# Quantisation of the feed-forward activations through int8 tiles instead of magic-number rounding and clipping, with the buffers and semaphores around it

A Trainium2 kernel in raw Bass, reviewed for correctness before it was run.

## The reference

~~~python
import numpy as np
import jax
import jax.numpy as jnp
def _softmax(x, axis=-1):
    return jax.nn.softmax(x, axis=axis)
def _gelu(x):
    return jax.nn.gelu(x, approximate=True)
def _silu(x):
    return jax.nn.silu(x)
def _sigmoid(x):
    return jax.nn.sigmoid(x)
def _layernorm(x, axis=-1, eps=1e-05):
    m = jnp.mean(x, axis=axis, keepdims=True)
    v = jnp.var(x, axis=axis, keepdims=True)
    return (x - m) / jnp.sqrt(v + eps)
def _scatter_add(tgt, idx, src, axis=0):
    return tgt.at[idx].add(src)
def _segment_sum(src, seg, n):
    return jax.ops.segment_sum(src, seg, n)
kernel_name = 'mk_flamingo_gated_d1_seqx_r4_4389c5'
def setup_inputs(seed: int=0):
    np.random.seed(seed)
    _w = jnp.asarray
    def _rec_inputs():
        import jax
        import jax.numpy as jnp
        _rk = jax.random.key(seed)
        x = 7.22e-05 + 1 * jax.random.normal(jax.random.fold_in(_rk, 1), (8, 256, 256), jnp.float32)
        _lenS = 256 - jax.random.randint(jax.random.fold_in(_rk, 7), (8,), 0, max(1, 256 // 4) + 1, jnp.int32)
        _lenS2 = 256 - jax.random.randint(jax.random.fold_in(_rk, 8), (8,), 0, max(1, 256 // 4) + 1, jnp.int32)
        _ctx_1024P = jax.random.normal(jax.random.fold_in(_rk, 11), (8, 16, 256), jnp.float32)
        _ctx_1024c = jax.random.dirichlet(jax.random.fold_in(_rk, 511), 0.3 * jnp.ones((16,), jnp.float32), (8, 256))
        _ctx_1024t = jnp.einsum('bsk,bkd->bsd', _ctx_1024c, _ctx_1024P)
        _ctx_1024t = _ctx_1024t * jax.lax.rsqrt(jnp.mean(jnp.square(_ctx_1024t)) + 1e-12) * 0.953939
        ctx_1024 = 4.13588e-05 + 0.999923 * (_ctx_1024t + 0.3 * jax.random.normal(jax.random.fold_in(_rk, 611), (8, 256, 256), jnp.float32))
        _validS = jnp.arange(256)[None, :] < _lenS[:, None]
        _validS2 = jnp.arange(256)[None, :] < _lenS2[:, None]
        _causal = jnp.tril(jnp.ones((256, 256), dtype=bool))
        mask_BxS2_bf1 = jnp.ones((8, 256), dtype=bool)
        mask_BxSxS2_bf1 = jnp.ones((8, 256, 256), dtype=bool)
        _g = jax.random.normal(jax.random.fold_in(_rk, 9001), (2, 1), jnp.float32)
        _g = jnp.sign(_g) * jnp.maximum(jnp.abs(_g), 1.0) + (_g == 0) * 1.0
        g_xattn = _g[0]
        g_ffn = _g[1]
        return (x, ctx_1024, mask_BxS2_bf1, mask_BxSxS2_bf1, g_xattn, g_ffn)
    x, ctx_1024, mask_BxS2_bf1, mask_BxSxS2_bf1, g_xattn, g_ffn = _rec_inputs()
    def _L0_xattn_setup():
        import jax, jax.numpy as jnp
        import numpy as np
        N, L, E, H = (4, 512, 256, 16)
        D = E // H
        key = jax.random.key(seed)
        ks = jax.random.split(key, 8)
        s = 1.0 / np.sqrt(E)
        return {'Q': jax.random.normal(ks[0], (N, L, E), jnp.float32), 'K': jax.random.normal(ks[1], (N, L, E), jnp.float32), 'V': jax.random.normal(ks[2], (N, L, E), jnp.float32), 'Wq': jax.random.normal(ks[3], (E, E), jnp.float32) * s, 'Wk': jax.random.normal(ks[4], (E, E), jnp.float32) * s, 'Wv': jax.random.normal(ks[5], (E, E), jnp.float32) * s, 'Wo': jax.random.normal(ks[6], (E, E), jnp.float32) * s, 'bo': jax.random.normal(ks[7], (E,), jnp.float32) * s, 'padding_mask': jnp.ones((N, L), dtype=bool), 'attention_mask': jnp.ones((N, L, L), dtype=bool)}
    _L0_xattn_all = _L0_xattn_setup()
    _L0_xattn_in = {k: v for k, v in _L0_xattn_all.items() if k in ('Wq', 'Wk', 'Wv', 'Wo', 'bo')}
    del _L0_xattn_all
    def _L0_ffn_setup():
        import jax, jax.numpy as jnp
        import numpy as np
        QMAX = 127.0
        def _ste_round(v):
            return v + jax.lax.stop_gradient(jnp.round(v) - v)
        def _act_fake_quant(x, clip_factor):
            scale = jax.nn.sigmoid(clip_factor) * jnp.max(jnp.abs(x)) / QMAX
            return jnp.clip(_ste_round(x / scale), -QMAX - 1.0, QMAX) * scale
        def _weight_fake_quant(w):
            scale = jnp.max(jnp.abs(w), axis=1, keepdims=True) / QMAX
            return jnp.clip(_ste_round(w / scale), -QMAX - 1.0, QMAX) * scale
        key = jax.random.key(seed)
        k1, k2, k3, k4 = jax.random.split(key, 4)
        B, S, H, I = (8, 2048, 256, 704)
        return {'x': jax.random.normal(k1, (B, S, H), dtype=jnp.float32), 'clip_x': jnp.full((1,), 4.0, dtype=jnp.float32), 'clip_down': jnp.full((1,), 4.0, dtype=jnp.float32), 'w_gate': jax.random.normal(k2, (I, H), dtype=jnp.float32) * 0.02, 'w_up': jax.random.normal(k3, (I, H), dtype=jnp.float32) * 0.02, 'w_down': jax.random.normal(k4, (H, I), dtype=jnp.float32) * 0.02}
    _L0_ffn_all = _L0_ffn_setup()
    _L0_ffn_in = {k: v for k, v in _L0_ffn_all.items() if k in ('clip_x', 'clip_down', 'w_gate', 'w_up', 'w_down')}
    del _L0_ffn_all
    return {'x': x, 'ctx_1024': ctx_1024, 'mask_BxS2_bf1': mask_BxS2_bf1, 'mask_BxSxS2_bf1': mask_BxSxS2_bf1, 'g_xattn': g_xattn, 'g_ffn': g_ffn, 'L0_xattn_Wq': _L0_xattn_in['Wq'], 'L0_xattn_Wk': _L0_xattn_in['Wk'], 'L0_xattn_Wv': _L0_xattn_in['Wv'], 'L0_xattn_Wo': _L0_xattn_in['Wo'], 'L0_xattn_bo': _L0_xattn_in['bo'], 'L0_ffn_clip_x': _L0_ffn_in['clip_x'], 'L0_ffn_clip_down': _L0_ffn_in['clip_down'], 'L0_ffn_w_gate': _L0_ffn_in['w_gate'], 'L0_ffn_w_up': _L0_ffn_in['w_up'], 'L0_ffn_w_down': _L0_ffn_in['w_down']}
def reference(x, ctx_1024, mask_BxS2_bf1, mask_BxSxS2_bf1, g_xattn, g_ffn, L0_xattn_Wq, L0_xattn_Wk, L0_xattn_Wv, L0_xattn_Wo, L0_xattn_bo, L0_ffn_clip_x, L0_ffn_clip_down, L0_ffn_w_gate, L0_ffn_w_up, L0_ffn_w_down):
    import jax
    import jax.numpy as jnp
    def _L0_xattn_ref(Q, K, V, Wq, Wk, Wv, Wo, bo, padding_mask, attention_mask):
        import jax, jax.numpy as jnp
        import numpy as np
        N, L, E, H = (4, 512, 256, 16)
        D = E // H
        n, lq, e = Q.shape
        q = jnp.einsum('nle,fe->nlf', Q, Wq).reshape(n, lq, H, D).transpose(0, 2, 1, 3)
        k = jnp.einsum('nle,fe->nlf', K, Wk).reshape(n, -1, H, D).transpose(0, 2, 1, 3)
        v = jnp.einsum('nle,fe->nlf', V, Wv).reshape(n, -1, H, D).transpose(0, 2, 1, 3)
        attn = jnp.einsum('nhqd,nhkd->nhqk', q, k) / jnp.sqrt(jnp.asarray(D, q.dtype))
        neg_inf = jnp.asarray(-jnp.inf, attn.dtype)
        attn = jnp.where(padding_mask[:, None, :, None], attn, neg_inf)
        attn = jnp.where(attention_mask[:, None], attn, neg_inf)
        p = jax.nn.softmax(attn, axis=-1)
        out = jnp.einsum('nhqk,nhkd->nhqd', p, v)
        out = out.transpose(0, 2, 1, 3).reshape(n, lq, e)
        return jnp.einsum('nle,fe->nlf', out, Wo) + bo
    def _L0_ffn_ref(x, clip_x, clip_down, w_gate, w_up, w_down):
        import jax, jax.numpy as jnp
        import numpy as np
        QMAX = 127.0
        def _ste_round(v):
            return v + jax.lax.stop_gradient(jnp.round(v) - v)
        def _act_fake_quant(x, clip_factor):
            scale = jax.nn.sigmoid(clip_factor) * jnp.max(jnp.abs(x)) / QMAX
            return jnp.clip(_ste_round(x / scale), -QMAX - 1.0, QMAX) * scale
        def _weight_fake_quant(w):
            scale = jnp.max(jnp.abs(w), axis=1, keepdims=True) / QMAX
            return jnp.clip(_ste_round(w / scale), -QMAX - 1.0, QMAX) * scale
        xq = _act_fake_quant(x, clip_x[0])
        gate = jnp.einsum('bsh,ih->bsi', xq, _weight_fake_quant(w_gate))
        up = jnp.einsum('bsh,ih->bsi', xq, _weight_fake_quant(w_up))
        h = _act_fake_quant(jax.nn.silu(gate) * up, clip_down[0])
        return jnp.einsum('bsi,hi->bsh', h, _weight_fake_quant(w_down))
    x = x + jnp.tanh(g_xattn[0]) * _L0_xattn_ref(_layernorm(x, axis=-1), ctx_1024, ctx_1024, L0_xattn_Wq, L0_xattn_Wk, L0_xattn_Wv, L0_xattn_Wo, L0_xattn_bo, mask_BxS2_bf1, mask_BxSxS2_bf1)
    x = x + jnp.tanh(g_ffn[0]) * _L0_ffn_ref(_layernorm(x, axis=-1), L0_ffn_clip_x, L0_ffn_clip_down, L0_ffn_w_gate, L0_ffn_w_up, L0_ffn_w_down)
    return x
_drawn_inputs = setup_inputs
def setup_inputs(seed=0):
    import zlib
    import numpy as np
    out = dict(_drawn_inputs(seed))
    spreads = {}
    factors = {}
    for name, (base, spread) in spreads.items():
        noise = np.random.default_rng([zlib.crc32(name.encode()), seed]).standard_normal(out[name].shape)
        drawn = base * np.exp(spread * noise) if base else spread * noise
        out[name] = jnp.asarray(drawn.astype(out[name].dtype))
    for name, factor in factors.items():
        out[name] = (out[name] * factor).astype(out[name].dtype)
    return out
~~~

## The kernel before

This version passed the check below.

Parts that the change does not touch are left out, as marked.

~~~python
from contextlib import ExitStack
import concourse.bass as bass
from concourse import mybir
P = 128
ALU = mybir.AluOpType
ACT = mybir.ActivationFunctionType
AX = mybir.AxisListType
F32 = mybir.dt.float32
BF16 = mybir.dt.bfloat16
U8 = mybir.dt.uint8
MAGIC = 12582912.0
QMAX = 127.0
MASKED = 1e30
EPS = 1e-5
class Chain:
    def __init__(self, engine, sem):
        self.engine, self.sem, self.base, self.n = engine, sem, 0, 0
    def then(self, instruction):
        instruction.then_inc(self.sem, 1)
        self.n += 1
        return self.base + self.n
    def wait(self):
        self.engine.wait_ge(self.sem, self.base + self.n)
    def step(self, instruction):
        self.then(instruction)
        self.wait()
    def loop(self, i, per_iteration):
        self.before = self.base + self.n
# ... lines 29 to 33 left out
def flamingo_block(nc, x, ctx_in, mask_rows, mask_full, g_xattn, g_ffn, Wq, Wk, Wv, Wo, bo,
                   clip_x, clip_down, w_gate, w_up, w_down, out):
    B, S, E = x.shape
    I = w_gate.shape[0]
    H = 16
    D = E // H
    EC = E // P
    QC = S // P
    NT = B * QC
    T = B * S
    IC = -(-I // P)
    ILAST = I - (IC - 1) * P
    GROUPS = H // 4
    TERM_GROUPS = ((0, 3, 0), (3, 2, 1), (5, 1, 2))
    HI, MID, LO = (0, 2), (1, 1), (2, 0)
    KR = 6 * D
    KM = KR + 2
    HH = H // 2
    NB = S // 32
    NCH = 4
    CW = T // NCH
    CT = CW // P
    ONTO = 5
    AHEAD = 2
    PE_AT = {"max_tr": 1, ("pv", 1): H + 1, ("out", 1): 2 * H + 3, "next_max_tr": 9, ("pv", 0): 9,
             ("out", 0): H + 11}
    DVE_AT = {("row_max", 0): 3 * H + 12, ("turn", 1): H + 4, ("rec", 1): H + 5, ("back", 1): H + 9,
              ("stats", 0): 2 * H + 12, ("stats", 1): 2 * H + 12, ("turn", 0): 12,
              ("rec", 0): 13, ("means", 0): 2 * H + 13, ("back", 0): H + 3}
    ACT_AT = {"max": 1, ("scaled", 1): 2 * H + 3, "next_max": 9, ("scaled", 0): H + 11}
    PE_LAST = {"max_tr": 1, ("pv", 1): H + 1, ("out", 1): 2 * H + 2, ("out", 0): H + 6, ("out", 2): H + 7, ("pv", 0): 9}
    ACT_LAST = {"max": 1, ("scaled", 1): 2 * H + 2, ("scaled", 0): H + 6, ("scaled", 2): H + 7}
    RING, LAST = ([slot for h in range(H) for slot in (("exp", h), *(what for what, at in places.items() if at % H == h
# ... lines 67 to 69 left out
    POOL_CHUNKS, DVE_CHUNKS = (1, 4), (0, 2, 3, 5)
    SCALE = float(D) ** -0.5
    assert E == 2 * P and S == 2 * P and D == 16 and CW == 512
    scratch = nc.dram_tensor("qk_parts", (B, 10, E, S), BF16).ap()
# ... lines 74 to 76 left out
    with ExitStack() as stack:
        def sb(name, shape, dt=F32):
            return stack.enter_context(nc.sbuf_tensor(name, shape, dt))
        def pb(name, shape, dt=F32):
            return stack.enter_context(nc.psum_tensor(name, shape, dt))
        def sem(name):
            return stack.enter_context(nc.semaphore(name))
# ... lines 84 to 139 left out
        used = [0]
        def part(size, first=False):
            used[0] = size if first else used[0] + size
            assert used[0] <= 8192
# ... lines 144 to 146 left out
        xn_t = part(2 * EC * S).rearrange("p (a n) -> p a n", a=2)
        ctx_t = part(2 * EC * S).rearrange("p (a n) -> p a n", a=2)
        parts = part(2 * 2 * 3 * EC * S // 2).bitcast(BF16).rearrange("p (a w k n) -> p a w k n", a=2, w=2, k=3)
        resid = sb("resid", [P, 2, 2, EC * S])
        turned = part(2 * S, True).rearrange("p (g j r) -> p g j r", g=2, j=NB)
        att = part(S).rearrange("p (j g d) -> p j g d", j=NB, g=2)
        att_t = part(2 * EC * S).rearrange("p (a c s) -> p a c s", a=2, c=EC)
        out_scaled = part(QC * E).rearrange("p (c e) -> p c e", c=QC)
        p_second = part(HH * QC * S).rearrange("p (h c s) -> p h c s", h=HH, c=QC)
        xq = part(2 * CT * E, True).rearrange("p (a t e) -> p a t e", a=2, t=CT)
        xq_b = part(3 * CT * E // 2).bitcast(BF16).rearrange("p (a t e) -> p a t e", a=3, t=CT)
        xq_t = part(EC * T // 2).bitcast(BF16).rearrange("p (c t) -> p c t", c=EC)
        silu = part(3 * CW).rearrange("p (a t) -> p a t", a=3)
        up_scaled = part(CW)
        h_round = wgu_rows[:].rearrange("p g c e -> p (g c e)").rearrange(
            "p (a c t) -> p a c t", a=CT, c=IC)
        hq = part(IC * T // 2, True).bitcast(BF16).rearrange("p (c t) -> p c t", c=IC)
        bank_a = pb("bank_a", [P, 3, 512])
        bank_b = pb("bank_b", [P, 4, 512])
        bank_o = pb("bank_o", [P, 512])
        bank_m = bank_a[:, 2]
        spare = (bank_o, bank_m)
        x_in = [sem(f"x_in{p}") for p in range(2)]
        c_in = [sem(f"c_in{p}") for p in range(2)]
        w_in = [sem(f"w_in{w}") for w in range(4)]
# ... lines 172 to 201 left out
        means_done, hat_done = sem("means_done"), sem("hat_done")
        row_done = sem("row_done")
        rs2_ready, amax_part, amax_spread, scale_ready = (
            sem("rs2_ready"), sem("amax_part"), sem("amax_spread"), sem("scale_ready"))
        poison_sum, x_over_scale, last_hat = sem("poison_sum"), sem("x_over_scale"), sem("last_hat")
        xq_ready, xq_tr, xq_t_ready = sem("xq_ready"), sem("xq_tr"), sem("xq_t_ready")
        pool_h_done, up_copied, pool_x = sem("pool_h_done"), sem("up_copied"), sem("pool_x")
        gate_done, up_done, silu_done, h_done = sem("gate_done"), sem("up_done"), sem("silu_done"), sem("h_done")
        pad_zero, h_scale_ready = sem("pad_zero"), sem("h_scale_ready")
        y_rounded, y_free, hq_ready = sem("y_rounded"), sem("y_free"), sem("hq_ready")
        down_done, y_scaled, x2_stored = sem("down_done"), sem("y_scaled"), sem("x2_stored")
        out_last, summed, row_sum, stored_act = sem("out_last"), sem("summed"), sem("row_sum"), sem("stored_act")
        dve_chain, pool_chain = sem("dve_chain"), sem("pool_chain")
        G, CLIP, TG, EXPC, SIG = (scal[:, n:n + 2] for n in (0, 2, 4, 6, 8))
        AMAX, S_X, INV_X, HMAX, S_H, INV_H, OUT_S, PSUM_, PALL, TMP, TMP2 = (scal[:, n:n + 1] for n in range(10, 21))
        block = stack.enter_context(nc.Block())
        def tiles(b):
            return slice(QC * b, QC * b + QC) if isinstance(b, int) else bass.ds(b * QC, QC)
        def tile(t):
# ... lines 221 to 259 left out
        def up_free(n, c):
            if c in POOL_CHUNKS:
                return up_copied, 2 * n + (c // 3 + 1)
            return product_free(n, c)
        def hats(n):
            return v_all[:, n * CT:(n + 1) * CT].rearrange("p t e -> p (t e)")
        def alone(engine):
# ... lines 267 to 272 left out
        def _(sp):
# ... lines 274 to 287 left out
            for g, w in enumerate((w_gate, w_up)):
                sp.dma_start(wgu_rows[:, g, 0:IC - 1],
                              w[0:(IC - 1) * P].rearrange("(c p) e -> p c e", p=P)).then_inc(ffn_w_in, 16)
                sp.dma_start(wgu_rows[0:ILAST, g, IC - 1], w[(IC - 1) * P:I]).then_inc(ffn_w_in, 16)
            sp.dma_start(wd_rows[:], w_down.rearrange("(c p) i -> p c i", p=P)).then_inc(ffn_w_in, 16)
            x_load(5)
# ... lines 294 to 357 left out
        def _(pool):
# ... lines 359 to 386 left out
            def lo_parts(b, p):
                for w in range(2):
                    pool.wait_ge(mid_done, 2 * b + w + 1)
                    pool.tensor_tensor(parts[:, p, w, LO[w]], resid[:, p, w], parts[:, p, w, MID[w]],
                                       ALU.subtract).then_inc(lo_done, 1)
            def project(b, p, i=None):
                project_rstd(b + 3, 1 - p)
                lo_parts(b, p)
# ... lines 395 to 410 left out
            def v_copy(b, p):
                alone(pool)
                pool.tensor_copy(v_cur[:, p, :, :, 0:D],
                                 v_all[:, tiles(b)].rearrange("p c (h d) -> p c h d", h=H)).then_inc(v_ready, 1)
            def max_split(b, half):
                pool.wait_ge(mf_done, 2 * b + half + 1)
# ... lines 417 to 439 left out
            def scale_heads(b, pair):
# ... lines 441 to 443 left out
                pool.tensor_tensor(att[:].rearrange("p j g d -> p g j d"), turned[:, :, :, 0:D],
                                   rec[:].unsqueeze(3).to_broadcast([P, 2, NB, D]), ALU.mult).then_inc(scaled_done, 1)
            def add_bias(b):
                pool.tensor_tensor(x_rows[:, tiles(b)], x_rows[:, tiles(b)],
# ... lines 448 to 470 left out
            lo_parts(5, 1)
            pool.wait_ge(v_stored, 2)
            pool.wait_ge(consts, 1)
            v_copy(0, 0)
# ... lines 475 to 477 left out
            pool.wait_ge(tg_ready, 1)
            pool.wait_ge(v_stored, B + 1)
            for b in range(B - 1):
                step(b, b % 2)
# ... lines 482 to 488 left out
            hat(B - 3, 1)
            second_rstd(B - 2, 0)
            hat(B - 2, 0)
            second_rstd(B - 1, 1)
            pool.wait_ge(rs2_ready, B + 1)
            pool.wait_ge(pv_done, GROUPS * B)
            pool.memset(h_all[ILAST:P, IC - 1], 0.0).then_inc(pad_zero, 1)
            pool.wait_ge(pad_zero, 2)
            def over_scale(n):
                pool.tensor_scalar(xq[:, n % 2].rearrange("p t e -> p (t e)"), hats(n), INV_X, MAGIC, ALU.mult, ALU.add
                                   ).then_inc(pool_x, 1)
            pool.wait_ge(scale_ready, 1)
            pool.wait_ge(last_hat, 1)
            pool.wait_ge(xq_ready, 2)
            over_scale(2)
            pool.wait_ge(xq_ready, 3)
            over_scale(3)
            for n in range(NCH):
                for m, c in enumerate(POOL_CHUNKS):
                    pool.wait_ge(silu_done, n * IC + c + 4)
                    pool.wait_ge(up_copied, 2 * n + m + 2)
                    pool.tensor_tensor(h_all[:, c, n * CW:(n + 1) * CW], up_scaled[:], silu[:, 1], ALU.mult
                                       ).then_inc(pool_h_done, 1)
            pool.wait_ge(x2_stored, 16 * ONTO)
            for b in range(ONTO):
                pool.wait_ge(y_scaled, b + 5)
                pool.dma_start(out_dram[:, tiles(b)], v_all[:, tiles(b)], accum_op=ALU.add).then_inc(summed, 16)
            for b in range(ONTO, B - 1):
                pool.wait_ge(y_scaled, b + 5)
                pool.tensor_tensor(x_rows[:, tiles(b)], x_rows[:, tiles(b)], v_all[:, tiles(b)], ALU.add
                                   ).then_inc(row_sum, 1)
        @block.scalar
        def _(act):
# ... lines 522 to 536 left out
            def xt_copy(b, p):
                act.wait_ge(xt_done, b + 1)
                act.activation(xn_t[:, p], bank_b[:, p], ACT.Copy).then_inc(xn_t_ready, 1)
            def project(b, p, j, ahead=True, pieces=(0, 0, 0), middle=None, first=None):
                for w, done in enumerate((q_done, k_done)):
                    act.wait_ge(done, b + 1)
                    if w == 0:
                        act.wait_ge(parts_out[p], 16 * j + 16)
                    act.activation(parts[:, p, w, HI[w]], bank_a[:, w], ACT.Copy).then_inc(hi_done, 1)
                    if w == 0:
                        if middle:
# ... lines 548 to 551 left out
                for w in range(2):
                    act.wait_ge(res_done, 2 * b + w + 3)
                    act.activation(parts[:, p, w, MID[w]], resid[:, p, w], ACT.Copy).then_inc(mid_done, 1)
                    if w == 0:
                        act.wait_ge(v_done, b + 1)
                        act.activation(v_all[:, tiles(b)], bank_o[:].rearrange("p (c e) -> p c e", c=QC), ACT.Copy
                                       ).then_inc(v_stored, 1)
                if ahead:
                    xt_copy(b + 2, p)
# ... lines 561 to 568 left out
            def max_copy(b, half, start=False):
# ... lines 570 to 572 left out
                src = bank_m if start and not half else ring_bank(b - 1 + half, "max_tr" if half else "next_max_tr")
                act.activation(max_f[:, half], src[0:HH, 0:S], ACT.Copy).then_inc(mf_done, 1)
            weight_pieces = [(wgu_rows[0:r, g, c], g * IC + c, r) for g in range(2) for c in range(IC)
                             for r in [P if c < IC - 1 else ILAST]]
# ... lines 577 to 592 left out
            act.activation(TG, G, ACT.Tanh).then_inc(tanhs, 1)
            act.activation(EXPC, CLIP, ACT.Exp, scale=-1.0).then_inc(tanhs, 1)
            project(4, 0, 2)
            act.wait_ge(ffn_w_in, 80)
# ... lines 597 to 600 left out
            def exp(b, h):
# ... lines 602 to 604 left out
                act.activation(probabilities(h), ring_bank(b, ("exp", h)).rearrange("p (c s) -> p c s", c=QC), ACT.Exp,
                               scale=SCALE).then_inc(exp_done, 1)
            def scaled_out(b, c, bank):
                act.wait_ge(wo_done, QC * b + c + 1)
                if b:
# ... lines 610 to 613 left out
            def ffn_weights(n):
                act.wait_ge(wq_tr, n + 1)
                bank = bank_b[:, n % 2].bitcast(BF16)
                if n < 6:
                    g, c = n // 3, 2 * (n % 3)
                    w = min(2 * P, I - c * P)
                    act.activation(wgu_t[:, g, :, c * P:c * P + w],
                                   bank[:, 0:2 * EC * P].rearrange("p (k f) -> p k f", k=EC)[:, :, 0:w],
                                   ACT.Copy).then_inc(wq_ready, 1)
                elif n < 9:
                    c = 2 * (n - 6)
                    w = 2 if n < 8 else 1
                    act.activation(wd_t[:, c:c + w], bank[:, 0:w * E].rearrange("p (c e) -> p c e", c=w),
                                   ACT.Copy).then_inc(wq_ready, 1)
                else:
                    act.activation(wd_t[0:ILAST, IC - 1], bank[0:ILAST, 0:E], ACT.Copy).then_inc(wq_ready, 1)
            def other(what, b, of, start=False):
                if what == "max":
# ... lines 632 to 661 left out
            def first_xq_copy(half):
                act.wait_ge(xq_tr, half + 1)
                cols = slice(half * 2 * P, (half + 1) * 2 * P)
                act.activation(xq_t[:, :, cols], spare[half][:].bitcast(BF16).rearrange("p (k t) -> p k t", k=EC)[:, :, cols],
                               ACT.Copy).then_inc(xq_t_ready, 1)
            def xq_copy(n):
                act.wait_ge(xq_tr, n + 2)
                act.activation(xq_t[:, :, bass.ds(n * CW, CW)],
                               bank_m[:].bitcast(BF16).rearrange("p (k t) -> p k t", k=EC), ACT.Copy
                               ).then_inc(xq_t_ready, 1)
            def silus(n, copy=True):
                for c in range(IC):
# ... lines 674 to 676 left out
                    act.wait_ge(*product_free(n, c))
                    act.activation(silu[0:r, c % 3], bank_b[0:r, c % 3], ACT.Silu,
                                   scale=w_scale_x[0:r, c:c + 1]).then_inc(silu_done, 1)
                    if c in POOL_CHUNKS:
                        act.wait_ge(up_done, u + 1)
                        act.activation(up_scaled[:], bank_a[:, 0], ACT.Copy, scale=w_scale_x[:, IC + c:IC + c + 1]
                                       ).then_inc(up_copied, 1)
                    if c == 3 and copy:
                        xq_copy(n + 1)
            act.activation(xq[:, 0, 2:4], v_all[:, 2:4], ACT.Identity, scale=INV_X, bias=magic[:]
                           ).then_inc(x_over_scale, 1)
            first_xq_copy(0)
            first_xq_copy(1)
            with act.Fori(0, NCH - 1) as n:
                silus(n)
            silus(3, copy=False)
            act.wait_ge(h_scale_ready, 1)
            for t in range(1, T // P):
                act.wait_ge(y_free, t + 1)
                act.activation(h_round[:, t % CT], h_all[:, :, t * P:(t + 1) * P], ACT.Identity,
                               scale=INV_H, bias=magic[:]).then_inc(y_rounded, 1)
            act.wait_ge(out_last, 2)
            act.dma_start(out_dram[:, T // P - 1], x_rows[:, T // P - 1]).then_inc(stored_act, 16)
            act.wait_ge(stored_act, 16)
        @block.vector
        def _(dve):
            chain = Chain(dve, dve_chain)
            dve.memset(v_cur[:, :, :, :, D:2 * D], 1.0).then_inc(consts, 1)
            dve.memset(minus_masked[:], -MASKED).then_inc(consts, 1)
            dve.memset(magic[:], MAGIC).then_inc(consts, 1)
            dve.memset(ones_f[:], 1.0).then_inc(consts, 1)
            for s, n in ((res_done, 2), (v_stored, 1), (h_done, 2), (pool_h_done, 1), (up_copied, 1), (y_free, CT), (y_scaled, 4)):
                dve.sem_inc(s, n)
            def stats(b, p, j):
                dve.wait_ge(x_in[p], j * 16 + 16)
                alone(dve)
                for c in range(QC):
                    chain.then(dve.bn_stats(stats1[:, p, c], x_rows[:, tile(b * QC + c)]))
                chain.wait()
                alone(dve)
                for c in range(QC):
# ... lines 718 to 725 left out
            def ctx_copy(b, p):
                dve.wait_ge(ct_done, b + 1)
                dve.tensor_copy(ctx_t[:, p], bank_b[:, 2 + p]).then_inc(ctx_t_ready, 1)
            def maxima(b, p, h, bank):
                dve.wait_ge(a_done, H * b + h + 1)
                dve.tensor_reduce(neg_max[:, p, :, h], bank.rearrange("p (c s) -> p c s", c=QC),
                                  axis=AX.X, op=ALU.max, negate=True).then_inc(max_done, 1)
            def residue(b, p, w):
                dve.wait_ge(hi_done, 2 * b + w + 1)
                dve.tensor_tensor(resid[:, p, w], bank_a[:, w], parts[:, p, w, HI[w]], ALU.subtract
                                  ).then_inc(res_done, 1)
            def project(b, p, j, xs=True, st=True):
                if xs:
# ... lines 739 to 777 left out
            dve.tensor_copy(pad_f[:], pad_u8[:]).then_inc(pad_ready, 1)
            chain.wait()
            dve.tensor_reduce(mask_all[:], mask_sum[:], axis=AX.X, op=ALU.min).then_inc(all_ready, 1)
            project(4, 0, 2)
            dve.wait_ge(full_counted, 1)
            chain.step(dve.tensor_tensor(poison[:], mask_sum[:], bank_m[:, 0:NT], ALU.min))
            dve.tensor_copy(full_rows[:], bank_m[:, NT:NT + 1]).then_inc(full_ready, 1)
            dve.wait_ge(tanhs, 2)
            dve.tensor_scalar(tg_bo[:], tg_bo[:], TG[:, 0:1], None, ALU.mult).then_inc(tg_ready, 1)
            chain.step(dve.tensor_scalar(EXPC, EXPC, 1.0, None, ALU.add))
            chain.then(dve.reciprocal(SIG, EXPC))
            chain.step(dve.reciprocal(poison[:], poison[:]))
            chain.step(dve.tensor_scalar(poison[:], poison[:], 0.0, None, ALU.mult))
            dve.tensor_reduce(PSUM_, poison[:], axis=AX.X, op=ALU.add).then_inc(poison_sum, 1)
            dve.tensor_scalar(gate_x[:], poison[:], TG[:, 0:1], None, ALU.add).then_inc(gate_ready, 1)
            chain.step(dve.tensor_reduce(w_amax[:, 2 * IC:], wd_rows[:], axis=AX.X, op=ALU.max, apply_absolute_value=True))
            chain.step(dve.tensor_scalar(w_scale[:], w_amax[:], 1.0 / QMAX, None, ALU.mult))
            dve.reciprocal(w_inv[:], w_scale[:]).then_inc(w_scaled, 1)
            project(5, 1, 2, st=False)
            def project_and_maxima(b, p, first):
                for w in range(2):
# ... lines 799 to 801 left out
                    dve.tensor_tensor(resid[:, p, w], bank_a[:, w], parts[:, p, w, HI[w]], ALU.subtract
                                      ).then_inc(res_done, 1)
                for h in range(first + 4, first + HH):
                    maxima(0, 0, h, bank_b[:, h % 4])
            project_and_maxima(6, 0, 0)
            project_and_maxima(7, 1, HH)
            def turn(b, pair, g=slice(0, 2)):
                dve.wait_ge(pv_done, GROUPS * b + 2 * pair + g.stop)
                if 2 * b + pair:
                    dve.wait_ge(scaled_done, min(2 * b + pair, 2 * B - 3))
                done = dve.transpose(turned[:, g].rearrange("p g j r -> p (g j r)"), bank_o[:, g.start * S:g.stop * S])
                done.then_inc(turn_done, 1)
            def reciprocals(b, pair, g=slice(0, 2), turns=1, own=False):
                dve.wait_ge(turn_done, 2 * b + pair + turns)
                if not own:
# ... lines 817 to 843 left out
            def row_means(b, p):
                chain.wait()
                if not (isinstance(b, int) and b == 0):
                    dve.wait_ge(hat_done, b)
# ... lines 848 to 855 left out
            def last_row_maxima():
                dve.wait_ge(means_done, B)
                dve.wait_ge(v_ready, B)
                for c in range(QC):
                    chain.then(dve.tensor_scalar(v_all[:, (B - 1) * QC + c], x_rows[:, (B - 1) * QC + c],
                                                 mv2_now[:, 1, c, 0:1], None, ALU.subtract))
                chain.wait()
                dve.tensor_reduce(row_max[:, tiles(B - 1)], v_all[:, tiles(B - 1)], axis=AX.X, op=ALU.max, apply_absolute_value=True
                                  ).then_inc(row_done, 1)
            def whole_weights(u):
# ... lines 866 to 872 left out
                if u == 3:
                    chain.wait()
                    for whole, _ in ranges:
                        done = dve.tensor_scalar(whole, whole, QMAX, -QMAX - 1, ALU.min, ALU.max)
# ... lines 877 to 895 left out
            def step(b, p, known=B):
                for h in range(H):
                    for what, of, q in at_head(DVE_AT, h, b, p, known):
                        other(what, of, q)
                    maxima(b + 1, 1 - p, h, bank_b[:, h % 4])
            def groups(b, pair, g=slice(0, 2), turns=1):
                turn(b, pair, g)
                reciprocals(b, pair, g, turns, own=True)
# ... lines 904 to 938 left out
            dve.wait_ge(row_done, B)
            last = slice((B - 1) * QC, B * QC)
            chain.step(dve.tensor_tensor(row_max[:, last], row_max[:, last], rs2[:, last], ALU.mult))
            dve.tensor_reduce(TMP, row_max[:], axis=AX.X, op=ALU.max).then_inc(amax_part, 1)
            dve.wait_ge(amax_spread, 1)
            chain.step(dve.tensor_reduce(AMAX, bank_m[:, 0:P], axis=AX.X, op=ALU.max))
            chain.step(dve.tensor_scalar(S_X, AMAX, SIG[:, 0:1], 1.0 / QMAX, ALU.mult, ALU.mult))
            dve.reciprocal(INV_X, S_X).then_inc(scale_ready, 1)
            dve.wait_ge(scale_ready, 1)
            def rounded(to, rows):
                chain.then(dve.tensor_scalar(to, rows, -MAGIC, QMAX, ALU.add, ALU.min))
            def clip(to):
                chain.wait()
                dve.tensor_scalar(to, to, -QMAX - 1, None, ALU.max).then_inc(xq_ready, 1)
            def quantise_ahead():
                for n in (2, 3):
                    dve.wait_ge(pool_x, n - 1)
                    rounded(xq_b[:, n - 1], xq[:, n % 2])
                chain.wait()
                for n in (2, 3):
                    clip(xq_b[:, n - 1])
            chain.step(dve.tensor_scalar(xq[:, 0, 0:2], v_all[:, 0:2], INV_X, MAGIC, ALU.mult, ALU.add))
            rounded(xq_b[:, 0, 0:2], xq[:, 0, 0:2])
            clip(xq_b[:, 0, 0:2])
            dve.wait_ge(x_over_scale, 1)
            rounded(xq_b[:, 0, 2:4], xq[:, 0, 2:4])
            chain.then(dve.tensor_scalar(w_scale_x[:], w_scale[:, 0:2 * IC], S_X, None, ALU.mult))
            clip(xq_b[:, 0, 2:4])
            chain.step(dve.tensor_scalar(xq[:, 1].rearrange("p t e -> p (t e)"), hats(1), INV_X, MAGIC, ALU.mult, ALU.add))
            dve.wait_ge(xq_tr, 2)
            rounded(xq_b[:, 0], xq[:, 1])
            clip(xq_b[:, 0])
            dve.wait_ge(pad_zero, 2)
            up_banks = (bank_b[:, 3], bank_a[:, 0], bank_a[:, 1])
            def h_maximum(n, c):
                r, u = (P if c < IC - 1 else ILAST), n * IC + c
                if c in POOL_CHUNKS:
                    dve.wait_ge(pool_h_done, 2 * n + c // 3 + 2)
                else:
                    dve.wait_ge(h_done, 4 * n + DVE_CHUNKS.index(c) + 3)
                chain.then(dve.tensor_reduce(h_max[0:r, tile(u)], h_all[0:r, c, bass.ds(n * CW, CW)], axis=AX.X, op=ALU.max,
                                             apply_absolute_value=True))
            def products(n, first=False):
                for c, maxima_of in zip(DVE_CHUNKS, ((), (0,), (2, 1), (3,))):
# ... lines 983 to 985 left out
                    dve.scalar_tensor_tensor(h_all[0:r, c, bass.ds(n * CW, CW)], up_banks[c % 3][0:r],
                                             w_scale_x[0:r, IC + c:IC + c + 1], silu[0:r, c % 3],
                                             ALU.mult, ALU.mult).then_inc(h_done, 1)
                    for m in maxima_of:
                        h_maximum(n, m)
# ... lines 991 to 995 left out
            for n in range(1, NCH):
                products(n)
            chain.wait()
            dve.tensor_reduce(TMP2, h_max[:], axis=AX.X, op=ALU.max).then_inc(amax_part, 1)
            dve.wait_ge(amax_spread, 2)
            chain.step(dve.tensor_reduce(HMAX, bank_m[:, 0:P], axis=AX.X, op=ALU.max))
            chain.step(dve.tensor_scalar(S_H, HMAX, SIG[:, 1:2], 1.0 / QMAX, ALU.mult, ALU.mult))
            dve.reciprocal(INV_H, S_H).then_inc(h_scale_ready, 1)
            dve.wait_ge(h_scale_ready, 1)
            dve.wait_ge(pad_zero, 2)
            chain.step(dve.tensor_scalar(h_round[:, 0], h_all[:, :, 0:P], INV_H, MAGIC, ALU.mult, ALU.add))
            def whole(b):
                def round_tile(i):
                    if i:
                        dve.wait_ge(y_rounded, i)
                    dve.tensor_scalar(hq[:, :, i * P:(i + 1) * P], h_round[:, i % CT], -MAGIC, None, ALU.add
                                      ).then_inc(y_free, 1)
                def clip_tile(i):
                    t = slice(i * P, (i + 1) * P)
                    dve.wait_ge(y_free, i + CT + 1)
                    dve.tensor_scalar(hq[:, :, t], hq[:, :, t], QMAX, -QMAX - 1, ALU.min, ALU.max
                                      ).then_inc(hq_ready, 1)
                i = b * QC
                round_tile(i)
                if b == 0:
                    clip_tile(i)
                round_tile(i + 1)
                if b:
                    clip_tile(i)
                clip_tile(i + 1)
            def scale_down(b):
                if b == 0:
                    chain.wait()
                dve.wait_ge(down_done, b + 1)
                dve.tensor_tensor(v_all[:, tiles(b)], bank_b[:, b % 4].rearrange("p (c e) -> p c e", c=QC),
                                  wd_scale[:].unsqueeze(1).to_broadcast([P, QC, E]), ALU.mult
                                  ).then_inc(y_scaled, 1)
            whole(0)
            chain.step(dve.tensor_scalar(OUT_S, S_H, TG[:, 1:2], None, ALU.mult))
# ... lines 1035 to 1040 left out
            for c in range(QC):
                t = (B - 1) * QC + c
                dve.wait_ge(down_done, B + c)
                chain.step(dve.tensor_tensor(v_all[:, t], (bank_b[:, 3, 0:E], bank_a[:, 0, 0:E])[c], wd_scale[:], ALU.mult))
                dve.tensor_tensor(x_rows[:, t], x_rows[:, t], v_all[:, t], ALU.add).then_inc(out_last, 1)
        @block.tensor
        def _(pe):
# ... lines 1048 to 1060 left out
            def x_tr(b, p, j):
# ... lines 1062 to 1072 left out
                done.then_inc(ct_done, 1)
            def max_tr(b, p, half, to, used):
                if used:
                    pe.wait_ge(*used)
# ... lines 1077 to 1080 left out
            def early_scores(h, masked):
# ... lines 1082 to 1095 left out
                done.then_inc(a_done, 1)
            def project(b, p, j, ahead=True, between=None, first=None):
                for w, (src, ready, done) in enumerate(((xn_t, xn_t_ready, q_done), (ctx_t, ctx_t_ready, k_done))):
                    pe.wait_ge(ready, b + 1)
                    pe.wait_ge(res_done, 2 * b + w + 1)
                    for f in range(EC):
                        for k in range(EC):
# ... lines 1103 to 1108 left out
                if first:
                    first()
                pe.wait_ge(v_stored, b + 1)
                for c in range(QC):
                    for k in range(EC):
# ... lines 1114 to 1168 left out
            def attend(masked):
# ... lines 1170 to 1195 left out
                def product_with_v(b, p, g, start=False):
# ... lines 1197 to 1206 left out
                    done.then_inc(pv_done, 1)
                def project_out(b, p, c, to, used):
                    if used:
                        pe.wait_ge(*used)
# ... lines 1211 to 1241 left out
                pe.wait_ge(ones_rows, 1)
                pe.wait_ge(res_done, 2 * B + 2)
                pe.wait_ge(v_stored, B + 1)
                for h in range(AHEAD):
                    scores_for_max(1, 1, 0, h)
# ... lines 1247 to 1268 left out
            def feed_forward():
                def spread(to, column):
                    return tr(to, column.to_broadcast([P, P]), ident_f[:])
                pe.wait_ge(diag_ready, 1)
                pe.wait_ge(poison_sum, 1)
                mm(bank_o[:, 0:E], ones_f[:], wd_diag[:].rearrange("p c e -> p (c e)"), start=True, stop=True)
                spread(bank_o[:, E:E + P], PSUM_).then_inc(diag_done, 1)
                pe.wait_ge(wq_ready, 10)
                pe.wait_ge(x2_done, QC * B)
                pe.wait_ge(amax_part, 1)
                spread(bank_m[:, 0:P], TMP).then_inc(amax_spread, 1)
                pe.wait_ge(wd_scale_ready, 1)
                def xq_transpose(n, buffer):
                    pe.wait_ge(xq_ready, n + 2)
                    bank = bank_m[:].bitcast(BF16)
                    for k in range(EC):
                        for t in range(CT):
                            done = tr(bank[:, k * CW + t * P:k * CW + (t + 1) * P], xq_b[:, buffer, t, k * P:(k + 1) * P],
                                      ident_b[:])
                    done.then_inc(xq_tr, 1)
                def first_xq_transpose(half):
                    pe.wait_ge(xq_ready, half + 1)
                    bank = spare[half][:].bitcast(BF16)
                    for k in range(EC):
                        for t in range(2 * half, 2 * half + 2):
                            done = tr(bank[:, k * CW + t * P:k * CW + (t + 1) * P], xq_b[:, 0, t, k * P:(k + 1) * P],
                                      ident_b[:])
                    done.then_inc(xq_tr, 1)
                first_xq_transpose(0)
                first_xq_transpose(1)
# ... lines 1299 to 1312 left out
                def gate_up(n, first=0, ahead=True):
                    pe.wait_ge(xq_t_ready, n + 2)
                    for c in range(first, IC):
                        r, u = (P if c < IC - 1 else ILAST), n * IC + c
                        for g, (to, free, done) in enumerate((
                                (bank_b[0:r, c % 3], (silu_done, u + 1), gate_done),
                                (up_banks[c % 3][0:r], up_free(n, c), up_done))):
                            pe.wait_ge(*free)
                            alone(pe)
                            for k in range(EC):
                                last = mm(to, wgu_t[:, g, k, c * P:c * P + r], xq_t[:, k, bass.ds(n * CW, CW)],
                                          start=(k == 0), stop=(k == EC - 1))
                            last.then_inc(done, 1)
                        if ahead and c == 2:
                            xq_transpose(n + 1, n)
                first_product()
                gate_up(0, first=1)
                for n in range(1, NCH - 1):
                    gate_up(n)
                gate_up(NCH - 1, ahead=False)
                pe.wait_ge(amax_part, 2)
                spread(bank_m[:, 0:P], TMP2).then_inc(amax_spread, 1)
                def down_tile(b, c, to):
                    pe.wait_ge(hq_ready, b * QC + c + 1)
                    for f in range(IC):
                        last = mm(to, hq[:, f, bass.ds(b * S + c * P, P)], wd_t[:, f],
                                  start=(f == 0), stop=(f == IC - 1))
                    return last
                def down(b, bank):
                    pe.wait_ge(y_scaled, b + 1)
                    for c in range(QC):
                        last = down_tile(b, c, bank_b[:, bank, c * E:(c + 1) * E])
                    last.then_inc(down_done, 1)
                pe.wait_ge(pad_zero, 2)
                for b in range(B - 1):
                    down(b, b % 4)
                pe.wait_ge(y_scaled, B)
                down_tile(B - 1, 0, bank_b[:, 3, 0:E]).then_inc(down_done, 1)
                down_tile(B - 1, 1, bank_a[:, 0, 0:E]).then_inc(down_done, 1)
# ... lines 1352 to 1358 left out
_INS = ['x', 'ctx_1024', 'mask_BxS2_bf1', 'mask_BxSxS2_bf1', 'g_xattn', 'g_ffn', 'L0_xattn_Wq', 'L0_xattn_Wk',
        'L0_xattn_Wv', 'L0_xattn_Wo', 'L0_xattn_bo', 'L0_ffn_clip_x', 'L0_ffn_clip_down', 'L0_ffn_w_gate',
        'L0_ffn_w_up', 'L0_ffn_w_down']
def kernel(**inputs):
# ... lines 1363 to 1368 left out
    for name in _INS:
# ... lines 1370 to 1373 left out
        args.append(nc.dram_tensor(f"in_{name}", a.shape, _mybir.dt.from_np(a.dtype), kind="ExternalInput").ap())
    shape = inputs['x'].shape
    out = nc.dram_tensor("out_0", shape, _mybir.dt.float32, kind="ExternalOutput").ap()
# ... lines 1377 to 1380 left out
~~~

## The change

The feed-forward part rounds its normalised input and its hidden product to whole steps in [-128, 127]. The old code added and subtracted `MAGIC` and then clipped. The new code writes the scaled values into int8 tiles (`x_int`, `h_int`), so that the dtype conversion does the rounding and saturating, and one `tensor_copy` turns them into bf16 for the matmuls. Int8 is small enough for every chunk to own its buffer, so the waits that recycled `xq`, `xq_b` and `h_round` go away, and the Scalar engine can quantise a whole batch per instruction.

~~~diff
--- before.py
+++ after.py
@@ -7,8 +7,9 @@
 AX = mybir.AxisListType
 F32 = mybir.dt.float32
 BF16 = mybir.dt.bfloat16
 U8 = mybir.dt.uint8
+I8 = mybir.dt.int8
 MAGIC = 12582912.0
 QMAX = 127.0
 MASKED = 1e30
 EPS = 1e-5
@@ -152,15 +153,15 @@
         att = part(S).rearrange("p (j g d) -> p j g d", j=NB, g=2)
         att_t = part(2 * EC * S).rearrange("p (a c s) -> p a c s", a=2, c=EC)
         out_scaled = part(QC * E).rearrange("p (c e) -> p c e", c=QC)
         p_second = part(HH * QC * S).rearrange("p (h c s) -> p h c s", h=HH, c=QC)
-        xq = part(2 * CT * E, True).rearrange("p (a t e) -> p a t e", a=2, t=CT)
-        xq_b = part(3 * CT * E // 2).bitcast(BF16).rearrange("p (a t e) -> p a t e", a=3, t=CT)
+        x_int = part(NCH * CT * E // 4, True).bitcast(I8).rearrange("p (a t e) -> p a t e", a=NCH, t=CT)
+        xq_b = part(NCH * CT * E // 2).bitcast(BF16).rearrange("p (a t e) -> p a t e", a=NCH, t=CT)
         xq_t = part(EC * T // 2).bitcast(BF16).rearrange("p (c t) -> p c t", c=EC)
         silu = part(3 * CW).rearrange("p (a t) -> p a t", a=3)
         up_scaled = part(CW)
-        h_round = wgu_rows[:].rearrange("p g c e -> p (g c e)").rearrange(
-            "p (a c t) -> p a c t", a=CT, c=IC)
+        h_int = wgu_rows[:].rearrange("p g c e -> p (g c e)").bitcast(I8).rearrange(
+            "p (b c t) -> p b c t", b=B, c=IC)
         hq = part(IC * T // 2, True).bitcast(BF16).rearrange("p (c t) -> p c t", c=IC)
         bank_a = pb("bank_a", [P, 3, 512])
         bank_b = pb("bank_b", [P, 4, 512])
         bank_o = pb("bank_o", [P, 512])
@@ -207,9 +208,9 @@
         xq_ready, xq_tr, xq_t_ready = sem("xq_ready"), sem("xq_tr"), sem("xq_t_ready")
         pool_h_done, up_copied, pool_x = sem("pool_h_done"), sem("up_copied"), sem("pool_x")
         gate_done, up_done, silu_done, h_done = sem("gate_done"), sem("up_done"), sem("silu_done"), sem("h_done")
         pad_zero, h_scale_ready = sem("pad_zero"), sem("h_scale_ready")
-        y_rounded, y_free, hq_ready = sem("y_rounded"), sem("y_free"), sem("hq_ready")
+        h_int_ready, hq_ready = sem("h_int_ready"), sem("hq_ready")
         down_done, y_scaled, x2_stored = sem("down_done"), sem("y_scaled"), sem("x2_stored")
         out_last, summed, row_sum, stored_act = sem("out_last"), sem("summed"), sem("row_sum"), sem("stored_act")
         dve_chain, pool_chain = sem("dve_chain"), sem("pool_chain")
         G, CLIP, TG, EXPC, SIG = (scal[:, n:n + 2] for n in (0, 2, 4, 6, 8))
@@ -494,15 +495,13 @@
             pool.wait_ge(pv_done, GROUPS * B)
             pool.memset(h_all[ILAST:P, IC - 1], 0.0).then_inc(pad_zero, 1)
             pool.wait_ge(pad_zero, 2)
             def over_scale(n):
-                pool.tensor_scalar(xq[:, n % 2].rearrange("p t e -> p (t e)"), hats(n), INV_X, MAGIC, ALU.mult, ALU.add
+                pool.tensor_scalar(x_int[:, n].rearrange("p t e -> p (t e)"), hats(n), INV_X, 0.0, ALU.mult, ALU.add
                                    ).then_inc(pool_x, 1)
             pool.wait_ge(scale_ready, 1)
             pool.wait_ge(last_hat, 1)
-            pool.wait_ge(xq_ready, 2)
             over_scale(2)
-            pool.wait_ge(xq_ready, 3)
             over_scale(3)
             for n in range(NCH):
                 for m, c in enumerate(POOL_CHUNKS):
                     pool.wait_ge(silu_done, n * IC + c + 4)
@@ -682,20 +681,19 @@
                         act.activation(up_scaled[:], bank_a[:, 0], ACT.Copy, scale=w_scale_x[:, IC + c:IC + c + 1]
                                        ).then_inc(up_copied, 1)
                     if c == 3 and copy:
                         xq_copy(n + 1)
-            act.activation(xq[:, 0, 2:4], v_all[:, 2:4], ACT.Identity, scale=INV_X, bias=magic[:]
-                           ).then_inc(x_over_scale, 1)
+            act.activation(x_int[:, 0, 2:4], v_all[:, 2:4], ACT.Copy, scale=INV_X).then_inc(x_over_scale, 1)
             first_xq_copy(0)
             first_xq_copy(1)
             with act.Fori(0, NCH - 1) as n:
                 silus(n)
             silus(3, copy=False)
             act.wait_ge(h_scale_ready, 1)
-            for t in range(1, T // P):
-                act.wait_ge(y_free, t + 1)
-                act.activation(h_round[:, t % CT], h_all[:, :, t * P:(t + 1) * P], ACT.Identity,
-                               scale=INV_H, bias=magic[:]).then_inc(y_rounded, 1)
+            act.activation(h_int[:, 0, :, P:S], h_all[:, :, P:S], ACT.Copy, scale=INV_H).then_inc(h_int_ready, 1)
+            for b in range(1, B):
+                act.activation(h_int[:, b], h_all[:, :, b * S:(b + 1) * S], ACT.Copy, scale=INV_H
+                               ).then_inc(h_int_ready, 1)
             act.wait_ge(out_last, 2)
             act.dma_start(out_dram[:, T // P - 1], x_rows[:, T // P - 1]).then_inc(stored_act, 16)
             act.wait_ge(stored_act, 16)
         @block.vector
@@ -704,9 +702,9 @@
             dve.memset(v_cur[:, :, :, :, D:2 * D], 1.0).then_inc(consts, 1)
             dve.memset(minus_masked[:], -MASKED).then_inc(consts, 1)
             dve.memset(magic[:], MAGIC).then_inc(consts, 1)
             dve.memset(ones_f[:], 1.0).then_inc(consts, 1)
-            for s, n in ((res_done, 2), (v_stored, 1), (h_done, 2), (pool_h_done, 1), (up_copied, 1), (y_free, CT), (y_scaled, 4)):
+            for s, n in ((res_done, 2), (v_stored, 1), (h_done, 2), (pool_h_done, 1), (up_copied, 1), (y_scaled, 4)):
                 dve.sem_inc(s, n)
             def stats(b, p, j):
                 dve.wait_ge(x_in[p], j * 16 + 16)
                 alone(dve)
@@ -944,31 +942,22 @@
             chain.step(dve.tensor_reduce(AMAX, bank_m[:, 0:P], axis=AX.X, op=ALU.max))
             chain.step(dve.tensor_scalar(S_X, AMAX, SIG[:, 0:1], 1.0 / QMAX, ALU.mult, ALU.mult))
             dve.reciprocal(INV_X, S_X).then_inc(scale_ready, 1)
             dve.wait_ge(scale_ready, 1)
-            def rounded(to, rows):
-                chain.then(dve.tensor_scalar(to, rows, -MAGIC, QMAX, ALU.add, ALU.min))
-            def clip(to):
-                chain.wait()
-                dve.tensor_scalar(to, to, -QMAX - 1, None, ALU.max).then_inc(xq_ready, 1)
+            def whole_x(n, t=slice(0, CT)):
+                dve.tensor_copy(xq_b[:, n, t], x_int[:, n, t]).then_inc(xq_ready, 1)
             def quantise_ahead():
                 for n in (2, 3):
                     dve.wait_ge(pool_x, n - 1)
-                    rounded(xq_b[:, n - 1], xq[:, n % 2])
-                chain.wait()
-                for n in (2, 3):
-                    clip(xq_b[:, n - 1])
-            chain.step(dve.tensor_scalar(xq[:, 0, 0:2], v_all[:, 0:2], INV_X, MAGIC, ALU.mult, ALU.add))
-            rounded(xq_b[:, 0, 0:2], xq[:, 0, 0:2])
-            clip(xq_b[:, 0, 0:2])
+                    whole_x(n)
+            chain.step(dve.tensor_scalar(x_int[:, 0, 0:2], v_all[:, 0:2], INV_X, None, ALU.mult))
+            whole_x(0, slice(0, 2))
+            chain.then(dve.tensor_scalar(x_int[:, 1].rearrange("p t e -> p (t e)"), hats(1), INV_X, None, ALU.mult))
             dve.wait_ge(x_over_scale, 1)
-            rounded(xq_b[:, 0, 2:4], xq[:, 0, 2:4])
+            whole_x(0, slice(2, 4))
             chain.then(dve.tensor_scalar(w_scale_x[:], w_scale[:, 0:2 * IC], S_X, None, ALU.mult))
-            clip(xq_b[:, 0, 2:4])
-            chain.step(dve.tensor_scalar(xq[:, 1].rearrange("p t e -> p (t e)"), hats(1), INV_X, MAGIC, ALU.mult, ALU.add))
-            dve.wait_ge(xq_tr, 2)
-            rounded(xq_b[:, 0], xq[:, 1])
-            clip(xq_b[:, 0])
+            chain.wait()
+            whole_x(1)
             dve.wait_ge(pad_zero, 2)
             up_banks = (bank_b[:, 3], bank_a[:, 0], bank_a[:, 1])
             def h_maximum(n, c):
                 r, u = (P if c < IC - 1 else ILAST), n * IC + c
@@ -1002,28 +991,14 @@
             chain.step(dve.tensor_scalar(S_H, HMAX, SIG[:, 1:2], 1.0 / QMAX, ALU.mult, ALU.mult))
             dve.reciprocal(INV_H, S_H).then_inc(h_scale_ready, 1)
             dve.wait_ge(h_scale_ready, 1)
             dve.wait_ge(pad_zero, 2)
-            chain.step(dve.tensor_scalar(h_round[:, 0], h_all[:, :, 0:P], INV_H, MAGIC, ALU.mult, ALU.add))
+            chain.step(dve.tensor_scalar(h_int[:, 0, :, 0:P], h_all[:, :, 0:P], INV_H, None, ALU.mult))
+            dve.tensor_copy(hq[:, :, 0:P], h_int[:, 0, :, 0:P]).then_inc(hq_ready, 1)
             def whole(b):
-                def round_tile(i):
-                    if i:
-                        dve.wait_ge(y_rounded, i)
-                    dve.tensor_scalar(hq[:, :, i * P:(i + 1) * P], h_round[:, i % CT], -MAGIC, None, ALU.add
-                                      ).then_inc(y_free, 1)
-                def clip_tile(i):
-                    t = slice(i * P, (i + 1) * P)
-                    dve.wait_ge(y_free, i + CT + 1)
-                    dve.tensor_scalar(hq[:, :, t], hq[:, :, t], QMAX, -QMAX - 1, ALU.min, ALU.max
-                                      ).then_inc(hq_ready, 1)
-                i = b * QC
-                round_tile(i)
-                if b == 0:
-                    clip_tile(i)
-                round_tile(i + 1)
-                if b:
-                    clip_tile(i)
-                clip_tile(i + 1)
+                dve.wait_ge(h_int_ready, b + 1)
+                t = slice(b * S + (P if b == 0 else 0), (b + 1) * S)
+                dve.tensor_copy(hq[:, :, t], h_int[:, b, :, P if b == 0 else 0:S]).then_inc(hq_ready, 1)
             def scale_down(b):
                 if b == 0:
                     chain.wait()
                 dve.wait_ge(down_done, b + 1)
@@ -1277,14 +1252,14 @@
                 pe.wait_ge(x2_done, QC * B)
                 pe.wait_ge(amax_part, 1)
                 spread(bank_m[:, 0:P], TMP).then_inc(amax_spread, 1)
                 pe.wait_ge(wd_scale_ready, 1)
-                def xq_transpose(n, buffer):
+                def xq_transpose(n):
                     pe.wait_ge(xq_ready, n + 2)
                     bank = bank_m[:].bitcast(BF16)
                     for k in range(EC):
                         for t in range(CT):
-                            done = tr(bank[:, k * CW + t * P:k * CW + (t + 1) * P], xq_b[:, buffer, t, k * P:(k + 1) * P],
+                            done = tr(bank[:, k * CW + t * P:k * CW + (t + 1) * P], xq_b[:, n, t, k * P:(k + 1) * P],
                                       ident_b[:])
                     done.then_inc(xq_tr, 1)
                 def first_xq_transpose(half):
                     pe.wait_ge(xq_ready, half + 1)
@@ -1323,18 +1298,18 @@
                                 last = mm(to, wgu_t[:, g, k, c * P:c * P + r], xq_t[:, k, bass.ds(n * CW, CW)],
                                           start=(k == 0), stop=(k == EC - 1))
                             last.then_inc(done, 1)
                         if ahead and c == 2:
-                            xq_transpose(n + 1, n)
+                            xq_transpose(n + 1)
                 first_product()
                 gate_up(0, first=1)
                 for n in range(1, NCH - 1):
                     gate_up(n)
                 gate_up(NCH - 1, ahead=False)
                 pe.wait_ge(amax_part, 2)
                 spread(bank_m[:, 0:P], TMP2).then_inc(amax_spread, 1)
                 def down_tile(b, c, to):
-                    pe.wait_ge(hq_ready, b * QC + c + 1)
+                    pe.wait_ge(hq_ready, b + 2 if b else c + 1)
                     for f in range(IC):
                         last = mm(to, hq[:, f, bass.ds(b * S + c * P, P)], wd_t[:, f],
                                   start=(f == 0), stop=(f == IC - 1))
                     return last
~~~

## The check

The check is the build for the chip, then a run in the instruction-level simulator with its race detector on. The run must end, and the outputs must be finite and agree with the reference within bounds. The ways it can end:

A. it passes
B. a data race: two accesses to the same memory (SBUF, PSUM or DRAM) that nothing orders, a PSUM bank conflict among them
C. a semaphore race: a wait that different increments can meet, or an increment or clear that is not ordered with a wait and can change what the wait sees
D. deadlock or hang: instructions wait on each other for ever, whether the build finds the cycle, the simulator stops, or the run times out
E. NaN or inf turns up in an output or on the way
F. wrong values: finite, but they differ from the reference by more than the check allows
G. a read of memory that was never written or still holds another tile's data, or an access out of bounds
H. the build refuses the kernel: no space, an operand or instruction that the hardware rules do not allow, or a check of the builder such as low-precision accumulation
I. the chip stops the program with an error

## The review, before the run

**Space and aliasing.** `x_int` takes 1024 fp32 columns, `xq_b` 2048, `xq_t` 2048, `silu` 1536 and `up_scaled` 512. That is 7168 columns, under the 8192 limit.

`hq` covers columns 0 to 6143, so it now overlaps `silu` 0 and 1 as well as the x buffers. DVE writes `hq` only after `amax_spread` 2. That follows every gate and up matmul, every transpose of `xq_b`, and the `pool_h_done` waits in `h_maximum`. Safe.

`x_int` lies over `turned`, `att` and part of `att_t`. Its writers run after `scale_ready`, which follows PE's `x2_done` wait. Safe.

`h_int` is 12288 bytes of `wgu_rows`, exactly 8 × 6 × 256. `h_round` covered the same bytes under the same `h_scale_ready` ordering. Safe.

**Removed waits.** Each chunk now owns `x_int[:, n]` and `xq_b[:, n]`. Pool therefore needs no `xq_ready`, and DVE needs no `xq_tr` wait. Pool still waits on `scale_ready` and `last_hat`.

**Counts.**
- `xq_ready` reaches 1 and 2 from the halves of chunk 0, then 3, 4 and 5. PE waits for 1, 2 and then `n + 2`. They match.
- `h_int_ready` is raised 8 times, and `whole(b)` waits for `b + 1`.
- `hq_ready` ends at 1 + 8 = 9. `down_tile` waits for 1, 2 and then `b + 2`, at most 9.
- ACT no longer waits on DVE for tile buffers, so no cycle appears.

**DVE's own hazards.** `chain.step` covers `x_int[:, 0, 0:2]`, and `x_over_scale` covers `[2:4]`. `chain.wait()` before `whole_x(1)` covers `x_int[:, 1]`. Safe.

**`w_scale_x`, the least trusted place.** DVE writes it. ACT reads it as `scale=w_scale_x[0:r, c:c + 1]` in every Silu, and again for `up_scaled`.

The write carries only `dve_chain`. No visible line makes ACT wait on that semaphore, so the order must come through `xq_ready`.

Before the change, `chain.then(... w_scale_x ...)` came ahead of `clip(xq_b[:, 0, 2:4])`. `clip` began with `chain.wait()` and only then raised `xq_ready` to 2. The path was `w_scale_x`, `xq_ready` 2, `first_xq_transpose(1)`, `xq_tr` 2, `first_xq_copy(1)`, first product, `gate_done`, Silu. It was closed.

Now `whole_x(0, slice(2, 4))` raises `xq_ready` to 2 before the `w_scale_x` instruction is issued. The first increment that follows its completion is `whole_x(1)`, which makes 3. PE waits for 3 only in `xq_transpose(1)`, and `gate_up` issues that after the products of chunk c = 2.

So `gate_done` 1, 2 and 3 carry nothing about `w_scale_x`. In trip n = 0 the Silus of c = 0, 1, 2 and the `up_scaled` copy of c = 1 read it unordered against its write. For these c the `product_free` waits should be met by the initial `sem_inc` of `h_done` and `pool_h_done`. From c = 3 on, real `h_done` increments repair the order.

In time the small write very probably lands long before the Silu, so values would look right. A detector that follows semaphores should still report it. Only an unseen wait in `silus` or `first_product` could close the gap, and the old ordering needed none.

**Numerics.** The scale contains sigmoid(4) ≈ 0.982, so the largest quotient is about 129.3. The int8 conversion on three engines must therefore round to nearest and saturate; no page states either. Wrapping would hit only the few extreme elements. Truncation would bias all of them, though the FFN term is small beside x.

**Build.** `ACT.Copy` with a pointer scale is already used for `up_scaled`. The int8 views follow the existing bitcast pattern. `P if b == 0 else 0:S` parses as intended.

Chances: A 18%, B 65%, C 1%, D 2%, E 1%, F 8%, G 1%, H 3%, I 1%.

Forecast: B.

## The result

The version failed with a data race.

~~~text
RaceCondition: Single-core race (core 0)
READ(w_scale_x) without proper synchronization with prior op WRITE(w_scale_x) which is DVE instruction #349, but this READ is only synchronized with DVE instructions through #348.
Prior Instruction I-2441 : DVE TensorScalarPtr out=[dt.float32@w_scale_x_set:[[12, 128], [1, 12]]] in=[dt.float32@w_scale_set:[[14, 128], [1, 12]], dt.float32@scal_set+11:[[24, 128], [1, 1]]] op0=AluOpType.mult reverse0=False op1=AluOpType.bypass reverse1=False apply_transpose=False is_tensor_scalar_addr=False is_scalar_tensor_tensor=False is_tensor_tensor_scan=False negate_second_output=False  update:S[dve_chain]++1
Current Instruction I-1627 : ACT Activation wait:S[h_done]>=R[Activation_tmp_1624] out=[dt.float32@arena_set+5120:[[8192, 128], [1, 512]]] in=[dt.float32@bank_b_set:[[2048, 128], [1, 512]], 0, dt.float32@w_scale_x_set:[[12, 128], [1, 1]], 0] func=ActivationFunctionType.Silu  update:S[silu_done]++1
~~~

## The repair

A later version passed the same check. Against the failing version:

~~~diff
--- before.py
+++ after.py
@@ -945,23 +945,22 @@
             dve.wait_ge(scale_ready, 1)
             def whole_x(n, t=slice(0, CT)):
                 dve.tensor_copy(xq_b[:, n, t], x_int[:, n, t]).then_inc(xq_ready, 1)
             def quantise_ahead():
                 for n in (2, 3):
                     dve.wait_ge(pool_x, n - 1)
                     whole_x(n)
             chain.step(dve.tensor_scalar(x_int[:, 0, 0:2], v_all[:, 0:2], INV_X, None, ALU.mult))
             whole_x(0, slice(0, 2))
-            chain.then(dve.tensor_scalar(x_int[:, 1].rearrange("p t e -> p (t e)"), hats(1), INV_X, None, ALU.mult))
+            chain.step(dve.tensor_scalar(w_scale_x[:], w_scale[:, 0:2 * IC], S_X, None, ALU.mult))
             dve.wait_ge(x_over_scale, 1)
             whole_x(0, slice(2, 4))
-            chain.then(dve.tensor_scalar(w_scale_x[:], w_scale[:, 0:2 * IC], S_X, None, ALU.mult))
-            chain.wait()
+            chain.step(dve.tensor_scalar(x_int[:, 1].rearrange("p t e -> p (t e)"), hats(1), INV_X, None, ALU.mult))
             whole_x(1)
             dve.wait_ge(pad_zero, 2)
             up_banks = (bank_b[:, 3], bank_a[:, 0], bank_a[:, 1])
             def h_maximum(n, c):
                 r, u = (P if c < IC - 1 else ILAST), n * IC + c
                 if c in POOL_CHUNKS:
                     dve.wait_ge(pool_h_done, 2 * n + c // 3 + 2)
                 else:
                     dve.wait_ge(h_done, 4 * n + DVE_CHUNKS.index(c) + 3)
~~~

## Why

**The fault.** The change altered the order of two DVE instructions: the write of `w_scale_x` and the instruction that raises `xq_ready` to 2.

In the version before, the write stood in front of `clip(xq_b[:, 0, 2:4])`. `clip` starts with `chain.wait()` and only then issues the instruction with `.then_inc(xq_ready, 1)`. So `xq_ready` at 2 meant that `w_scale_x` was complete.

The failing version has no `clip`. Its `whole_x` increments directly:

`whole_x(0, slice(2, 4))`
`chain.then(dve.tensor_scalar(w_scale_x[:], w_scale[:, 0:2 * IC], S_X, None, ALU.mult))`

Now `xq_ready` reaches 2 one instruction before the write. The write itself raises only `dve_chain`, as the tool's `update:S[dve_chain]++1` shows. The `chain.wait()` that follows makes DVE wait, not ACT.

**How the message comes about.** ACT learns of DVE's progress here through PE. `first_xq_transpose(1)` waits for `xq_ready` 2 and raises `xq_tr` to 2. `first_xq_copy(1)` on ACT waits for that value. The loop of `silus(n)` follows directly.

The next `xq_ready` increment, to 3, comes after the write. In the printed lines PE waits for it only in `xq_transpose(1)`, which `gate_up` calls after the products of c = 2.

The reported read can be placed. `x_int` (1024), `xq_b` (2048) and `xq_t` (2048) end at arena column 5120, so the output `arena_set+5120` is `silu[:, 0]`. The operand `w_scale_x_set` has no offset, so the column is 0 and c is 0. The instruction's own wait is on `h_done`, and it adds no later DVE instruction to what ACT knows. That fits the first trip, with the initial `sem_inc` of 2 on `h_done`.

The tool says ACT is ordered through DVE #348 and the write is #349. In code order, the DVE instruction just before the write is the copy that raises `xq_ready` to 2.

**The repair.** `chain.step` on the `w_scale_x` write, placed above `whole_x(0, slice(2, 4))`, is the cure. DVE waits for the write to finish before it issues the copy. `xq_ready` 2, `xq_tr` 2 and then every Silu and `up_scaled` copy therefore follow it. This is real ordering and does not merely silence the check.

The `x_int[:, 1]` write moves below that copy. Its `chain.step` takes over the old `chain.wait()` and still orders it before `whole_x(1)`. The move is not needed for the race. With the write left in its old place, the wait on `w_scale_x` would cover it too, at the price of delaying the second half of chunk 0 (not run).

**What is not settled.** The tool reports one read. Whether the reads at c = 1 and 2 and the `up_scaled` copy would be reported as well is not shown. Nothing shows that a wrong value was read. The int8 rounding is unchanged by the repair, and the repaired version passed the check with it.

## On a chip

It is a real missing order: the Trainium skill's page "Trainium Architecture — The Big Picture" says engines run in parallel and synchronise only through semaphores, so ACT could in principle scale the gate by whatever `w_scale_x` held before. By the code, the 12-column write follows its predecessor on DVE with no wait between, while ACT must first pass PE's transposes, its own copy and the first product, so harm is unlikely in practice. No chip run is shown.

## The review in hindsight

The review forecast B and named the right tensor, writer and reader. The deciding step was asking which increment first follows the write: "Now `whole_x(0, slice(2, 4))` raises `xq_ready` to 2 before the `w_scale_x` instruction is issued." It set this against the old path through `clip` and its `chain.wait()`.

Two small points. It ran the old path on through "first product, `gate_done`, Silu", but ACT's own wait for `xq_tr` 2 in `first_xq_copy(1)` already gives the order. That is the shorter proof, and it is also why the repair covers every later ACT read.

It also wrote "From c = 3 on, real `h_done` increments repair the order". That rests on `product_free`, whose body is left out, and no run tests it.

The doubt about int8 rounding and saturation was reasonable to raise. The repaired version keeps that conversion and passed.

## What to carry to other kernels

When a change removes a helper that waits before it increments, list every write which that wait also covered, including small side tensors that are not the helper's subject. For each one, find the first semaphore increment at or after its completion that the reading engine actually waits for, directly or through another engine, and check that this wait comes before the read. A wait on the writer's own engine orders nothing for another engine unless a later increment carries it there.
